# A change to a kernel

A Trainium2 kernel in Tile for eight cores. Each change is traced through the code before it is run; then its result is given, and at the end why.

## The inputs

From the reference program:

~~~python
kernel_name = 'mk_adj_resnorm_d4_adj_r2_22e05a'
~~~

The reference program's inputs, by name, type and shape, before any split over the cores:

~~~text
x: bfloat16 [4096, 128]
adj: bfloat16 [4096, 4096]
L0_gnn_W_self: bfloat16 [128, 128]
L0_gnn_W_neigh: bfloat16 [128, 128]
L1_gnn_kernel: bfloat16 [128, 128]
L1_gnn_bias: bfloat16 [128]
L2_gnn_W1: bfloat16 [128, 128]
L2_gnn_b1: bfloat16 [128]
L2_gnn_W2: bfloat16 [128, 128]
L2_gnn_b2: bfloat16 [128]
L3_gnn_W: bfloat16 [128, 128]
L3_gnn_b: bfloat16 [128]
~~~

## The kernel

This version passes the check below.

~~~python
from concourse import mybir
import concourse.bass as bass
from concourse.masks import make_identity
F32 = mybir.dt.float32
BF = mybir.dt.bfloat16
ALU = mybir.AluOpType
ACTF = mybir.ActivationFunctionType
ET = mybir.EngineType
GROUPS = [list(range(8))]
def input_shard_spec():
    return {"adj": (("core_a", "core_b", "hbm"), None)}
def kernel(tc, ins, outs):
    nc = tc.nc
    out = outs[0]
    x, adj = ins["x"], ins["adj"]
    with tc.sbuf_pool(name="sb", bufs=1) as pool, tc.psum_pool(name="ps", bufs=1) as pp:
        A = [pool.tile([128, 4096], BF, name=f"A{t}") for t in range(4)]
        X = pool.tile([128, 8, 2, 256], BF, name="X")
        own = pool.tile([128, 2, 256], BF, name="own")
        def load_a(t, h):
            u, v = t // 2, t % 2
            src = adj[u * 256:(u + 1) * 256, h * 2048:(h + 1) * 2048].rearrange("(p v) j -> p v j", v=2)
            nc.sync.dma_start(out=A[t][:, h * 2048:(h + 1) * 2048], in_=src[:, v, :])
        load_a(0, 0)
        nc.sync.dma_start(out=X[:], in_=x.rearrange("(r u p v) d -> p r u (v d)", r=8, u=2, p=128))
        load_a(0, 1)
        for t in range(1, 4):
            load_a(t, 0)
            load_a(t, 1)
        names = ["L0_gnn_W_self", "L0_gnn_W_neigh", "L1_gnn_kernel", "L2_gnn_W1", "L2_gnn_W2", "L3_gnn_W"]
        W = {}
        for i, n in enumerate(names):
            W[n] = pool.tile([128, 128], BF, name=n)
            (nc.scalar if i < 2 else nc.gpsimd).dma_start(out=W[n][:], in_=ins[n][:, :])
        pid = nc.gpsimd.partition_id()
        nc.gpsimd.dma_start(out=own[:], in_=x[bass.ds(pid * 512, 512), :].rearrange("(u p v) d -> p u (v d)", u=2, p=128))
        B = {}
        for n in ["L1_gnn_bias", "L2_gnn_b1", "L2_gnn_b2", "L3_gnn_b"]:
            B[n] = pool.tile([1, 128], BF, name=n)
            nc.gpsimd.dma_start(out=B[n][:], in_=ins[n].rearrange("(o d) -> o d", o=1))
        idf = pool.tile([128, 128], F32, name="idf")
        make_identity(nc, idf[:])
        idb = pool.tile([128, 128], BF, name="idb")
        nc.vector.tensor_copy(idb[:], idf[:])
        ones = pool.tile([1, 128], BF, name="ones")
        nc.vector.memset(ones[:], 1.0)
        eps = pool.tile([128, 1], F32, name="eps")
        nc.vector.memset(eps[:], 1e-5)
        warm = pool.tile([128, 512], BF, name="warm")
        nc.vector.memset(warm[:], 0.0)
        AT = pool.tile([128, 16, 512], F32, name="AT")
        ATb = AT[:].bitcast(BF).rearrange("p g (i two) -> p g two i", two=2)
        H = [[pool.tile([128, 8, 128], BF, name=f"H{q}_{t}") for t in range(4)] for q in range(6)]
        junk = pool.tile([128, 2048], BF, name="junk")
        degp = pool.tile([128, 4, 2], F32, name="degp")
        deg = pool.tile([128, 4], F32, name="deg")
        rdeg = pool.tile([128, 4], F32, name="rdeg")
        z2 = pool.tile([128, 4, 128], F32, name="z2")
        tp = [pp.tile([128, 512], F32, name=f"tp{i}") for i in range(3)]
        yps = [pp.tile([128, 512], F32, name=f"y{i}") for i in range(4)]
        misc = pp.tile([128, 512], F32, name="misc")
        def hpiece(q, t):
            if q == 0:
                u, v = t // 2, t % 2
                return lambda r: X[:, r, u, v * 128:(v + 1) * 128]
            return lambda r: H[q - 1][t][:, r, :]
        def mm(q, t, r, b, start, stop):
            u, v = t // 2, t % 2
            nc.tensor.matmul(yps[b][:, 0:128], hpiece(q, t)(r), ATb[:, r * 2 + u, v, b * 128:(b + 1) * 128], start=start, stop=stop)
        def zp(q, t):
            return misc[:, t * 128:(t + 1) * 128] if q == 0 else (tp + [misc])[t][:, 0:128]
        resid = [None] * 4
        with tc.collective(replica_groups=GROUPS, shared_outs=[t[:] for row in H for t in row], sems=24) as cc:
            def send(q, t, src):
                inc = cc.remote_dma_broadcast_einops(H[q][t][:], src[:], remote_sem=cc.sems[q * 4 + t], repeat="R p f -> S p R f")
                cc.wait_inc(cc.sems[q * 4 + t], inc, acquire=[H[q][t][:]])
            WN = ["L0_gnn_W_neigh", "L1_gnn_kernel", "L2_gnn_W1", "L2_gnn_W2", "L3_gnn_W", "L3_gnn_W"]
            BN = [None, "L1_gnn_bias", "L2_gnn_b1", "L2_gnn_b2", "L3_gnn_b", "L3_gnn_b"]
            def copy_y(q, t):
                yt = pool.tile([128, 128], BF, name=f"yt{q}_{t}")
                nc.scalar.copy(yt[:], yps[t][:, 0:128])
                return yt
            def epilogue(q, t, yt):
                z = zp(q, t)
                if BN[q] is not None:
                    nc.tensor.matmul(z, ones[:], B[BN[q]][:], start=True, stop=False)
                nc.tensor.matmul(z, yt[:], W[WN[q]][:], start=BN[q] is None, stop=True)
                o = pool.tile([128, 128], BF, name=f"o{q}_{t}")
                if q == 2:
                    nc.vector.tensor_scalar(out=o[:], in0=z, scalar1=0.0, scalar2=None, op0=ALU.max)
                elif q == 4:
                    nc.scalar.activation(out=o[:], in_=z, func=ACTF.Silu)
                else:
                    s = pool.tile([128, 128], F32, name=f"s{q}_{t}")
                    if q == 0:
                        nc.vector.scalar_tensor_tensor(out=s[:], in0=z, scalar=rdeg[:, t:t + 1], in1=z2[:, t, :], op0=ALU.mult, op1=ALU.add)
                    elif q == 5:
                        g = pool.tile([128, 128], F32, name=f"g{q}_{t}")
                        nc.scalar.activation(out=g[:], in_=z, func=ACTF.Silu)
                        nc.vector.tensor_tensor(out=s[:], in0=g[:], in1=resid[t][:], op=ALU.add)
                    else:
                        nc.vector.scalar_tensor_tensor(out=s[:], in0=z, scalar=0.0, in1=resid[t][:], op0=ALU.max, op1=ALU.add)
                    st = pool.tile([128, 6], F32, name=f"st{q}_{t}")
                    mv = pool.tile([128, 2], F32, name=f"mv{q}_{t}")
                    nc.vector.bn_stats(st[:], s[:])
                    nc.vector.bn_aggr(mv[:], st[:])
                    sd = pool.tile([128, 1], F32, name=f"sd{q}_{t}")
                    nc.scalar.activation(out=sd[:], in_=mv[:, 1:2], func=ACTF.Sqrt, bias=eps[:])
                    nc.vector.reciprocal(out=sd[:], in_=sd[:])
                    nc.vector.tensor_scalar(out=o[:], in0=s[:], scalar1=mv[:, 0:1], scalar2=sd[:], op0=ALU.subtract, op1=ALU.mult)
                    resid[t] = o
                send(q, t, o)
            pending = []
            def tick():
                for e in list(pending):
                    e[0] -= 1
                    if e[0] <= 0:
                        pending.remove(e)
                        e[1]()
            def finish_block(q, t, lag):
                yt = copy_y(q, t)
                pending.append([lag, lambda: epilogue(q, t, yt)])
            with tc.manual_schedule(engines={ET.PE}):
                for k in range(16):
                    nc.tensor.matmul(misc[:], warm[:, 0:128], warm[:], start=True, stop=True)
                n = 0
                def transp(t, g):
                    nonlocal n
                    pt = tp[n % 3]
                    Af = A[t][:].bitcast(F32)
                    for i in range(4):
                        w = g * 4 + i
                        nc.tensor.transpose(pt[:, i * 128:(i + 1) * 128], Af[:, w * 128:(w + 1) * 128], idf[:])
                    dst = AT[:, g * 4:(g + 1) * 4, t * 128:(t + 1) * 128]
                    src = pt[:].rearrange("p (k i) -> p k i", k=4)
                    nc.scalar.copy(dst, src)
                    n += 1
                def degree(t):
                    for h in range(2):
                        nc.vector.tensor_scalar(out=junk[:], in0=A[t][:, h * 2048:(h + 1) * 2048], scalar1=1.0, scalar2=None,
                                                op0=ALU.mult, op1=ALU.add, accum_out=degp[:, t, h:h + 1])
                    nc.vector.tensor_tensor(out=deg[:, t:t + 1], in0=degp[:, t, 0:1], in1=degp[:, t, 1:2], op=ALU.add)
                    nc.vector.tensor_scalar(out=deg[:, t:t + 1], in0=deg[:, t:t + 1], scalar1=1.0, scalar2=None, op0=ALU.max)
                    nc.vector.reciprocal(out=rdeg[:, t:t + 1], in_=deg[:, t:t + 1])
                def mm0(t, g):
                    for i in range(4):
                        ru = g * 4 + i
                        for v in range(2):
                            mm(0, (ru % 2) * 2 + v, ru // 2, t, start=(ru == 0 and v == 0), stop=(ru == 15 and v == 1))
                todo = []
                for t in range(4):
                    degree(t)
                    for g in range(4):
                        transp(t, g)
                        todo.append((t, g))
                        if len(todo) > 2:
                            a = todo.pop(0)
                            mm0(*a)
                            tick()
                            if a[1] == 3:
                                finish_block(0, a[0], 2)
                        if (t, g) == (0, 2):
                            xT = pool.tile([128, 4, 128], BF, name="xT")
                            xTp = misc[:].bitcast(BF)[:, 0:512]
                            for k in range(4):
                                u, v = k // 2, k % 2
                                nc.tensor.transpose(xTp[:, k * 128:(k + 1) * 128], own[:, u, v * 128:(v + 1) * 128], idb[:])
                            nc.vector.tensor_copy(xT[:].rearrange("p k i -> p (k i)"), xTp)
                        if (t, g) == (1, 0):
                            for k in range(4):
                                nc.tensor.matmul(misc[:, k * 128:(k + 1) * 128], xT[:, k, :], W["L0_gnn_W_self"][:], start=True, stop=True)
                            nc.vector.tensor_tensor(out=z2[:].rearrange("p k d -> p (k d)"), in0=misc[:], in1=own[:].rearrange("p u f -> p (u f)"), op=ALU.add)
                for a in todo:
                    mm0(*a)
                    tick()
                    if a[1] == 3:
                        finish_block(0, a[0], 2)
                for q in range(1, 6):
                    order = [(0, -1), (1, 0), (2, 0), (1, 1), (3, 0), (2, 1), (3, 1), (1, 2), (2, 2), (3, 2), (1, 3), (2, 3), (3, 3)]
                    for k, b in order:
                        if b < 0:
                            for r in range(8):
                                for c in range(4):
                                    mm(q, k, r, c, start=(r == 0), stop=False)
                                if r % 2 == 1:
                                    tick()
                        else:
                            for r in range(8):
                                mm(q, k, r, b, start=False, stop=(k == 3 and r == 7))
                            tick()
                        if k == 3:
                            finish_block(q, b, 1)
                while pending:
                    tick()
        for t in range(4):
            u, v = t // 2, t % 2
            dst = out.rearrange("(r u p v) d -> p r u v d", r=8, u=2, p=128)[:, :, u, v, :]
            nc.sync.dma_start(out=dst, in_=H[5][t][:])
~~~

## The check

Each version is built for the chip and then run in the instruction-level simulator with its race detector on. The run must end, and the outputs must be finite and agree with the reference within bounds. A version can fail by a data race, a semaphore race, a deadlock, NaN or inf, wrong values, a read of memory that it has not written, or a refusal by the build. The simulator fills memory that was never written with NaN and refuses most reads of bytes that still belong to an earlier tile. Tile gives a tile its slot at its first write; tiles of one tag take their slots in the order in which the code first writes them, while other ready work may be reordered; a deadlock over slots is found when the kernel is built. The race detector takes semaphore waits and drains, with what follows from them, as order. Queue order serves between TensorE's matmuls and transposes, except in the row-tile case below; on another engine it does not order a compute instruction's write after an earlier compute instruction's read, whatever the distance. It also counts as data races, when nothing orders them, two engines on one PSUM bank and 32-partition quadrant, reads included; two matmuls from different row tiles of one tiling mode into one bank and quadrant; and two Pool instructions in which different Q7 cores both read or both write the same 16 partitions, the cores being counted from each operand's start partition. A wait on an engine's compute instruction covers its earlier compute instructions. Most reads of SBUF or PSUM bytes last written under another tensor's name are refused, padding included.

## Change 1, to the kernel above

~~~diff
--- before.py
+++ after.py
@@ -25,29 +25,30 @@
         nc.sync.dma_start(out=X[:], in_=x.rearrange("(r u p v) d -> p r u (v d)", r=8, u=2, p=128))
         load_a(0, 1)
         for t in range(1, 4):
-            load_a(t, 0)
-            load_a(t, 1)
-        names = ["L0_gnn_W_self", "L0_gnn_W_neigh", "L1_gnn_kernel", "L2_gnn_W1", "L2_gnn_W2", "L3_gnn_W"]
+            u, v = t // 2, t % 2
+            src = adj[u * 256:(u + 1) * 256, :].rearrange("(p v) j -> p v j", v=2)
+            nc.sync.dma_start(out=A[t][:], in_=src[:, v, :])
+        idf = pool.tile([128, 128], F32, name="idf")
+        make_identity(nc, idf[:])
+        warm = pool.tile([128, 512], BF, name="warm")
+        nc.vector.memset(warm[:], 0.0)
+        idb = pool.tile([128, 128], BF, name="idb")
+        nc.vector.tensor_copy(idb[:], idf[:])
+        eps = pool.tile([128, 1], F32, name="eps")
+        nc.vector.memset(eps[:], 1e-5)
+        expo = pool.tile([128, 1], F32, name="expo")
+        nc.vector.memset(expo[:], -0.5)
+        names = ["L0_gnn_W_neigh", "L0_gnn_W_self", "L1_gnn_kernel", "L2_gnn_W1", "L2_gnn_W2", "L3_gnn_W"]
         W = {}
         for i, n in enumerate(names):
             W[n] = pool.tile([128, 128], BF, name=n)
             (nc.scalar if i < 2 else nc.gpsimd).dma_start(out=W[n][:], in_=ins[n][:, :])
-        pid = nc.gpsimd.partition_id()
-        nc.gpsimd.dma_start(out=own[:], in_=x[bass.ds(pid * 512, 512), :].rearrange("(u p v) d -> p u (v d)", u=2, p=128))
         B = {}
         for n in ["L1_gnn_bias", "L2_gnn_b1", "L2_gnn_b2", "L3_gnn_b"]:
-            B[n] = pool.tile([1, 128], BF, name=n)
-            nc.gpsimd.dma_start(out=B[n][:], in_=ins[n].rearrange("(o d) -> o d", o=1))
-        idf = pool.tile([128, 128], F32, name="idf")
-        make_identity(nc, idf[:])
-        idb = pool.tile([128, 128], BF, name="idb")
-        nc.vector.tensor_copy(idb[:], idf[:])
-        ones = pool.tile([1, 128], BF, name="ones")
-        nc.vector.memset(ones[:], 1.0)
-        eps = pool.tile([128, 1], F32, name="eps")
-        nc.vector.memset(eps[:], 1e-5)
-        warm = pool.tile([128, 512], BF, name="warm")
-        nc.vector.memset(warm[:], 0.0)
+            B[n] = pool.tile([128, 128], BF, name=n)
+            nc.gpsimd.dma_start(out=B[n][:], in_=ins[n].rearrange("(o d) -> o d", o=1).broadcast_to([128, 128]))
+        pid = nc.vector.partition_id()
+        nc.vector.tensor_copy(own[:], X[:, bass.ds(pid, 1), :, :].rearrange("p o u f -> p (o u) f"))
         AT = pool.tile([128, 16, 512], F32, name="AT")
         ATb = AT[:].bitcast(BF).rearrange("p g (i two) -> p g two i", two=2)
         H = [[pool.tile([128, 8, 128], BF, name=f"H{q}_{t}") for t in range(4)] for q in range(6)]
@@ -83,7 +84,7 @@
             def epilogue(q, t, yt):
                 z = zp(q, t)
                 if BN[q] is not None:
-                    nc.tensor.matmul(z, ones[:], B[BN[q]][:], start=True, stop=False)
+                    nc.tensor.matmul(z, idb[:], B[BN[q]][:], start=True, stop=False)
                 nc.tensor.matmul(z, yt[:], W[WN[q]][:], start=BN[q] is None, stop=True)
                 o = pool.tile([128, 128], BF, name=f"o{q}_{t}")
                 if q == 2:
@@ -105,8 +106,12 @@
                     nc.vector.bn_stats(st[:], s[:])
                     nc.vector.bn_aggr(mv[:], st[:])
                     sd = pool.tile([128, 1], F32, name=f"sd{q}_{t}")
-                    nc.scalar.activation(out=sd[:], in_=mv[:, 1:2], func=ACTF.Sqrt, bias=eps[:])
-                    nc.vector.reciprocal(out=sd[:], in_=sd[:])
+                    if q == 5:
+                        nc.vector.tensor_scalar(out=mv[:, 1:2], in0=mv[:, 1:2], scalar1=1e-5, scalar2=None, op0=ALU.add)
+                        nc.gpsimd.tensor_tensor(out=sd[:], in0=mv[:, 1:2], in1=expo[:], op=ALU.pow)
+                    else:
+                        nc.scalar.activation(out=sd[:], in_=mv[:, 1:2], func=ACTF.Sqrt, bias=eps[:])
+                        nc.vector.reciprocal(out=sd[:], in_=sd[:])
                     nc.vector.tensor_scalar(out=o[:], in0=s[:], scalar1=mv[:, 0:1], scalar2=sd[:], op0=ALU.subtract, op1=ALU.mult)
                     resid[t] = o
                 send(q, t, o)
@@ -179,11 +184,10 @@
                     order = [(0, -1), (1, 0), (2, 0), (1, 1), (3, 0), (2, 1), (3, 1), (1, 2), (2, 2), (3, 2), (1, 3), (2, 3), (3, 3)]
                     for k, b in order:
                         if b < 0:
-                            for r in range(8):
-                                for c in range(4):
+                            for c in range(4):
+                                for r in range(8):
                                     mm(q, k, r, c, start=(r == 0), stop=False)
-                                if r % 2 == 1:
-                                    tick()
+                                tick()
                         else:
                             for r in range(8):
                                 mm(q, k, r, b, start=False, stop=(k == 3 and r == 7))
~~~

### Trace

1. The diff, hunk by hunk.
 - Loads: A[1], A[2] and A[3] each arrive in one whole-row DMA; A[0] keeps its two halves.
 - Constants: `idf`, `warm`, `idb` and `eps` move up, `expo` [128,1] F32 is new, and `ones` goes.
 - Weights: the first two names swap places, both still on the scalar queue.
 - Biases: the B tiles become [128,128], filled by a broadcast DMA.
 - `own`: filled by a VectorE copy out of `X` at a register index, instead of a DMA from DRAM.
 - Epilogue: the bias matmul takes `idb` in place of `ones`.
 - Norm: for q == 5 only, an in-place add on `mv[:, 1:2]` and a GpSimd pow with `expo`.
 - First pass of each later layer: the r and c loops swap, with one tick per c.

2. Loads. For t=1, u=0 and v=1: `adj[0:256, :]` becomes [128, 2, 4096], and `src[:, 1, :]` is [128, 4096], which matches `A[1][:]`. For t=3, u=1 and v=1, rows 256 to 511 are used. Row u*256+2p+v lands on partition p, as in `load_a`. The halves were columns 0:2048 and 2048:4096, so the same bytes are written. Each partition is one 8192-byte run, far from the HWDGE descriptor limit. `degree` and `transp` read these tiles under the same names.

3. Moved constants. Is anything read before its write? `make_identity(nc, idf[:])` precedes the `idb` copy. `warm` is set before the 16 warm matmuls. `expo` is written whole by `nc.vector.memset(expo[:], -0.5)`. The only reader of `ones` was the bias matmul, and that line now names `idb`, so no dangling name remains.

4. Weights. Both L0 weights keep their own named tile and are loaded by name: `in_=ins[n][:, :]`. The swap alters only the issue order. W_self is read at (1, 0) and W_neigh in epilogue 0, each through its tile dependency.

5. Biases. `ins[n].rearrange("(o d) -> o d", o=1)` is [1,128], and the broadcast makes it [128,128] with a partition step of 0 on the DRAM side. The Trainium skill's DMA page allows a source to repeat; only a destination must name each element once. No cast takes place, since the old DMA moved the same dtype into BF. All 128 rows are written before use.
 The matmul `nc.tensor.matmul(z, idb[:], B[BN[q]][:], start=True, stop=False)` gives z[i,d] = sum over p of idb[p,i]*B[p,d] = B[i,d], the bias on every row. The old form gave ones times the single row, which is the same value. K is now 128 instead of 1, both operands start at partition 0 and are bf16, and 128 fp32 columns fit the bank. The second matmul accumulates on bits set by the first, in one bank, with no row tiling. Per partition each B tile is still 256 bytes, so space does not grow there; removing `ones` outweighs `expo`.

6. `own`. The old rows were pid*512 + u*256 + 2p + v, laid out as [p, u, (v d)]. `X` holds, at [p, r, u, (v d)], row r*512 + u*256 + 2p + v. With r = pid these are identical. For pid=0 the offset is 0 elements, for pid=3 it is 1536, and for pid=7 it is 3584, ending at 4096, the end of the X row.
 Does the rearrange hold? After the slice, o has size 1 and step 512, and u has size 2 and step 256, so (o u) is one dim of 2 with step 256. The result [128, 2, 256] matches `own[:]`.
 Partitions come from dim 0 only, and the register moves the offset along the row. The byte offset is a multiple of 1024, so it is aligned. Both operands are in SBUF and start in quadrant 0. The register comes from `nc.vector.partition_id()`, on the same engine that uses it.

7. Ordering around `own`. The writer is VectorE after the X DMA, a dependency Tile sees on `X`. Readers are the PE transposes at (0, 2) and the VectorE add into `z2`. Could PE's fixed order form a cycle with VectorE? PE at (0, 2) waits for the copy, which waits only for the X DMA; nothing that copy needs comes from PE. `degree(0)` needs only A[0]. The xT copy follows the transposes. No cycle closes here.

8. The norm for q == 5. `bn_aggr` writes mean and variance into mv. `tensor_scalar` adds 1e-5 in place on one [128,1] column, the same elements in and out. Then sd = (var+1e-5)^-0.5, the value that Sqrt with bias `eps` and a reciprocal gave. Variance is non-negative, so the base is at least 1e-5 and no NaN arises.
 Operands: mv, `expo` and `sd` are all F32 in SBUF, so GpSimd's ban on PSUM is not touched. Whether GpSimd takes `ALU.pow` in a tensor_tensor the Trainium skill does not say; no printed line refuses it, so this remains a small build risk.
 Hazards: VectorE to Pool on mv, and Pool to VectorE on sd, are cross-engine dependencies through tiles, so Tile puts semaphores there. All Pool operands start at partition 0, so core k touches partitions 16k to 16k+15 in each instruction, and no two cores share a 16-partition block. The mean column `mv[:, 0:1]` is untouched, and the final `tensor_scalar` has two F32 pointer scalars, so they share a dtype.
 Names carry q and t, so each sd and mv is a fresh tile.

9. Could the pow on Pool's queue delay something into a deadlock? It needs only this core's `s5_t`, which needs layer 5's PSUM sums and hence H[4] from all cores. The H[4] sends come from epilogue 4, which needs no pow. After pow(5,t) comes only send(5,t) and the output, so no core's pow waits on another core's pow.

10. The loop swap. Old: r outer, c inner, ticks after r=1,3,5,7, four ticks. New: ticks after c=0,1,2,3, also four. For c=0, r=0 starts `yps[0]` and r=1..7 accumulate; then c=1 in `yps[1]`, to c=3 in `yps[3]`. Each bank has one open group, and its `start` comes at its own r=0, so no other group's bits are cleared. Later blocks (1,0) to (3,3) continue with start=False and stop at k=3, r=7.

11. Pending work under the new ticks. Entering q=1, finish_block(0,3,2) left lag 2: it fires after c=1. Entering q=2 and later, finish_block(q-1,3,1) fires after c=0. Is `yps[3]` overwritten before being copied? `yt = copy_y(q, t)` is issued within finish_block, before the next layer's matmuls, so the c=3 start waits on that ACT read.
 Across cores, the c=0 matmuls need H[q-1][0] from everyone. For q=1, epilogue(0,0) fired during t=1's groups. For q≥2, epilogue(q-1,0) fired at the tick of (2,1). Both precede on PE. The delayed epilogue(q-1,3) produces H[q-1][3], first needed at (3,0), after the four ticks. H[q-1][1] and H[q-1][2] were sent before the layer began. No circular wait arises.

12. z banks. Epilogue(q-1,3) writes `misc` while c=1 or later writes `yps`, different banks. Layer 0's four z columns in `misc` are single start-and-stop matmuls, so a bit clear loses no partial sum. Semaphore indices q*4+t still run 0 to 23, each used once.

13. Weighing. No fault was found. The riskiest new access is the register-indexed read of `X` by VectorE; it is closed by `X`'s layout "p r u (v d)" and by the copy's dependency on that tile. The remaining doubt is builder acceptance of the Pool pow and of the vector-engine partition id. The forecast is that the version passes.

Verdict before the run: it passes the check (chance of passing: 84 in 100).

### Result

The version passed the check.

## Why change 1 passed

A near version was refused by the build:

~~~text
AssertionError: tensor_scalar on nc.gpsimd: op0=add and op1=pow must each be one of bypass, add, subtract, mult, max, min, is_equal, is_gt, is_ge, is_le, is_lt, the Pool engine's TENSOR_SCALAR op set (neuron-cc: NCC_IXCG966 "Instruction engine check failed (Pool)"; a bit-vector op pair is a Vector-engine-only form there, NCC_IBIR766). not_equal and the bit-vector ops run on nc.vector.tensor_scalar; divide, pow, mod and abs_max on neither engine's tensor_scalar
~~~

From that version to this one:

~~~diff
--- before.py
+++ after.py
@@ -37,4 +37,6 @@
         eps = pool.tile([128, 1], F32, name="eps")
         nc.vector.memset(eps[:], 1e-5)
+        expo = pool.tile([128, 1], F32, name="expo")
+        nc.vector.memset(expo[:], -0.5)
         names = ["L0_gnn_W_neigh", "L0_gnn_W_self", "L1_gnn_kernel", "L2_gnn_W1", "L2_gnn_W2", "L3_gnn_W"]
         W = {}
@@ -106,5 +108,6 @@
                     sd = pool.tile([128, 1], F32, name=f"sd{q}_{t}")
                     if q == 5:
-                        nc.gpsimd.tensor_scalar(out=sd[:], in0=mv[:, 1:2], scalar1=1e-5, scalar2=-0.5, op0=ALU.add, op1=ALU.pow)
+                        nc.vector.tensor_scalar(out=mv[:, 1:2], in0=mv[:, 1:2], scalar1=1e-5, scalar2=None, op0=ALU.add)
+                        nc.gpsimd.tensor_tensor(out=sd[:], in0=mv[:, 1:2], in1=expo[:], op=ALU.pow)
                     else:
                         nc.scalar.activation(out=sd[:], in_=mv[:, 1:2], func=ACTF.Sqrt, bias=eps[:])
~~~

The easiest place to break was the last normalisation, where for q == 5 the ScalarE `Sqrt` and the VectorE reciprocal give way to a power of -0.5 on the Pool engine. The near version did it in one instruction, `nc.gpsimd.tensor_scalar(... op0=ALU.add, op1=ALU.pow)`. The build refused that: the message lists the Pool `tensor_scalar` op set, and pow is not in it.

This version splits the work. `nc.vector.tensor_scalar(out=mv[:, 1:2], ..., op0=ALU.add)` adds the 1e-5 on VectorE, and `nc.gpsimd.tensor_tensor(out=sd[:], in0=mv[:, 1:2], in1=expo[:], op=ALU.pow)` takes the exponent as a tensor, a form the build accepted. `expo` is written whole by `nc.vector.memset(expo[:], -0.5)` before that read. All three operands are F32 in SBUF and start at partition 0, so each Q7 core stays on its own 16 partitions.

The other risks close in the code. `X[:, bass.ds(pid, 1), :, :]` picks the rows that the removed DMA read. `idb` times the broadcast bias gives the bias on every row. The swapped loop keeps one open accumulation group per `yps` bank and still ticks four times. The rule on Pool `tensor_scalar` comes from the message.

The trace in hindsight. The forecast was right. Step 8 decided it: it checked operands, values and order of the pow, and left its acceptance by the build open. The result settles that doubt: pow in a Pool `tensor_tensor` builds, while the near version's Pool `tensor_scalar` with pow does not. It also settles the other doubt of step 13, `nc.vector.partition_id()` feeding a VectorE copy. The acceptance of the pow rested on a guess, since no printed line or page gives the Pool op set for `tensor_tensor`. Behaviour on a chip: not run.

To carry over. When arithmetic moves to the Pool engine, check each op against the op set of that instruction form there: pow was refused in `tensor_scalar` and accepted in `tensor_tensor` with the exponent in a written tile.
